# A change to a kernel

A Trainium2 kernel in raw Bass. Each change is traced through the code before it is run; then its result is given, and at the end why.

## The inputs

From the reference program:

~~~python
kernel_name = 'mk_conv_preact_d2_conv_nhwc128_1a83eb'
~~~

The reference program's inputs, by name, type and shape:

~~~text
x: float32 [4, 32, 128, 128]
L0_conv_norm1_w: float32 [1]
L0_conv_norm1_b: float32 [1]
L0_conv_Kcw: float32 [1, 32, 32, 17, 2]
L0_conv_Ksw: float32 [32, 1]
L0_conv_Qcw: float32 [1, 32, 32, 17, 2]
L0_conv_Qsw: float32 [32, 1]
L0_conv_Vcw: float32 [1, 32, 32, 17, 2]
L0_conv_Vsw: float32 [32, 1]
L0_conv_Pcw: float32 [32, 1, 64, 33, 2]
L0_conv_Psw: float32 [1, 32]
L0_conv_attn_w: float32 [1]
L0_conv_attn_b: float32 [1]
L0_conv_norm2_w: float32 [1]
L0_conv_norm2_b: float32 [1]
L0_conv_m0cw: float32 [1, 1, 64, 33, 2]
L0_conv_m0sw: float32 [1, 1]
L0_conv_m1cw: float32 [1, 1, 64, 33, 2]
L0_conv_m1sw: float32 [1, 1]
L0_conv_mon_w: float32 [1]
L0_conv_mon_b: float32 [1]
L1_conv_weight_real: float32 [32, 32, 128, 65]
L1_conv_weight_imag: float32 [32, 32, 128, 65]
~~~

## The kernel

This version passes the check below. Parts that the changes do not touch are left out, as marked.

~~~python
import math
import numpy as np
import concourse.bass as bass
from concourse import mybir
from contextlib import ExitStack
F32 = mybir.dt.float32
ALU = mybir.AluOpType
ACT = mybir.ActivationFunctionType
AX = mybir.AxisListType
NB, NT, NHD = 4, 32, 32
HH = WW = 128
NI = NB * NT
NG = 32
KW, KH = 33, 64
M2 = KW * KH
RW, RH = 17, 32
NUN = 3 * RW + 1
NCH = NUN // 4
GI = 8
NGRP = NI // GI
GPB = NT // GI
EPS = 1e-5
KWF = WW // 2 + 1
CB = 3
NBLK = KW // CB
# ... lines 26 to 37 stand in the diff
    n = np.arange(128)
    k = np.concatenate([np.arange(32), np.arange(-32, 0)])
    j = np.arange(KW)
    ph = 2 * np.pi * np.outer(n, k) / 128
    c["fh"] = np.concatenate([np.cos(ph), -np.sin(ph)], 1) / 128
    th = 2 * np.pi * np.outer(n, j) / 128
    c["fw1"] = np.stack([np.cos(th), -np.sin(th)], 2).reshape(128, -1) / 128
    c["fw2"] = np.stack([np.sin(th), np.cos(th)], 2).reshape(128, -1) / 128
    c["eh"] = np.concatenate([np.cos(ph).T, -np.sin(ph).T], 0)
# ... lines 47 to 76 left out
    for kw in range(KW):
# ... lines 78 to 85 left out
    r = list(k).index(-32)
    s[:, r] = 0
    s[:, 64 + r] = 0
    s[r, r] = 1
    c["ny"] = 64 * (s @ s.T)
    ka, kb = np.arange(65), np.arange(1, 64)
    c["qh"] = np.concatenate([np.cos(2 * np.pi * np.outer(n, ka) / 128), np.sin(2 * np.pi * np.outer(n, kb) / 128)], 1) / 128
# ... lines 93 to 106 stand in the diff
    shape = list(v.shape)
    shape[dim] = n
    return v.broadcast_to(shape)
class Chain:
    def __init__(self, eng, sem):
        self.eng, self.sem, self.n = eng, sem, 0
    def link(self, ins):
        self.n += 1
        ins.then_inc(self.sem, 1)
        self.eng.wait_ge(self.sem, self.n)
# ... lines 117 to 128 left out
def nth(b, u):
    return GPB // 2 * b + u // 2
def wait(eng, sem, value):
    if not (isinstance(value, int) and value <= 0):
        eng.wait_ge(sem, value)
def per_batch(eng, body):
    body(0)
    with eng.Fori(1, NB) as b:
        body(b)
def build(nc, a, c, out):
    x = a["x"].rearrange("b t h w -> (b t) h w")
    xf = x.rearrange("i h w -> i (h w)")
    xo = out.rearrange("b t h w -> (b t) h w")
    def dram(name, shape):
        return nc.dram_tensor(name, shape, F32, kind="Internal").ap()
    xs = dram("xs", (NI, 2 * KW, KH))
    xns = dram("xns", (NI, 3, M2))
# ... lines 146 to 154 stand in the diff
    def sems(name, n):
        return [sem(f"{name}_{i}") for i in range(n)]
    def sem(name):
        assert name not in names
        names.add(name)
        h = nc.alloc_semaphore(name=name)
# ... lines 161 to 166 left out
            def _(pool):
                for h in held:
                    pool.sem_clear(h)
        while held:
            nc.release_semaphore(held.pop())
    with top:
        def keep(name, shape):
            return top.enter_context(nc.sbuf_tensor(name, shape, F32))
# ... lines 175 to 191 left out
        pa = keep("pa", [128, KW, 2, KH])
# ... lines 193 to 201 left out
        with ExitStack() as p1:
            def sb(name, shape):
                return p1.enter_context(nc.sbuf_tensor(name, shape, F32))
            def pb(name, shape):
                return p1.enter_context(nc.psum_tensor(name, shape, F32))
            xd = sb("xd", [128, GPB, GI * WW])
            yb = sb("yb", [128, 2, 2, GI, KH])
            xst = sb("xst", [2 * KW, 2, GI, KH])
# ... lines 210 to 212 left out
            gs = sb("gs", [128, 4, NG])
# ... lines 214 to 226 left out
            rows = sb("rows", [128, 4, NHD])
# ... lines 228 to 232 left out
            pg = pb("pg", [128, 512])
            pw = pb("pw", [128, 512])
            s_x = sems("image_rows_loaded", 2)
            s_xd = sems("row_group_loaded", GPB)
            s_w = sem("weights_loaded")
# ... lines 238 to 249 left out
            s_col = sem("weight_columns_ready")
# ... lines 251 to 258 left out
            root = Root(sem("p1_root_asked"), sem("p1_root_given"))
# ... lines 260 to 262 left out
            def _(sp):
# ... lines 264 to 266 left out
                def load(b):
                    for u in range(GPB):
                        wait(sp, s_f1, GPB * b + u + 1 - GPB)
                        sp.dma_start(xd[:, u, :].rearrange("h (g w) -> h g w", g=GI),
                                     x[bass.ds((b * GPB + u) * GI, GI)].rearrange("g h w -> h g w")).then_inc(s_xd[u], 16)
# ... lines 272 to 279 left out
            def _(pool):
                def store(b):
# ... lines 282 to 290 left out
            def _(act):
                for n, t in kept:
                    act.dma_start(t[:, :], c[n]).then_inc(s_const, 16)
                for i, n in enumerate(SCALARS):
                    src = a["L0_conv_" + n]
# ... lines 296 to 298 left out
                for i, n in enumerate(("Ksw", "Qsw", "Vsw", "Psw")):
                    src = a["L0_conv_" + n]
# ... lines 301 to 315 left out
                def copy(b):
# ... lines 317 to 333 left out
            def _(pe):
# ... lines 335 to 361 left out
                def transform(b):
# ... lines 363 to 483 left out
            def sb(name, shape):
                return p2.enter_context(nc.sbuf_tensor(name, shape, F32))
            def pb(name, shape):
                return p2.enter_context(nc.psum_tensor(name, shape, F32))
# ... lines 488 to 500 left out
            at = sb("at", [128, NI])
# ... lines 502 to 553 left out
            def _(pool):
                pool.wait_ge(s_xn, 1)
                pool.wait_ge(s_xh, 1)
                nc.gpsimd.tensor_tensor(xsum[:, :, :], xt[:, :, 0, :], xt[:, :, 1, :], ALU.add).then_inc(s_sum, 1)
# ... lines 558 to 689 left out
            def sb(name, shape):
                return p3.enter_context(nc.sbuf_tensor(name, shape, F32))
            def pb(name, shape):
                return p3.enter_context(nc.psum_tensor(name, shape, F32))
# ... lines 694 to 770 left out
                def mix(t, u, turn):
                    wait(pe, s_mc, t - 1)
                    nc.tensor.matmul(pm[u][:, :], mt[:, :], xa[:, bass.ds(t * 512, 512)], start=True, stop=True).then_inc(s_mm, 1)
# ... lines 774 to 803 left out
        yall = keep("yall", [128, NI, WW])
        spec = ExitStack()
        tt = spec.enter_context(nc.sbuf_tensor("tt", [128, 2 * KW, NI], F32))
        fac = ExitStack()
# ... lines 808 to 849 left out
            def sb(name, shape):
                return p4.enter_context(nc.sbuf_tensor(name, shape, F32))
            def pb(name, shape):
                return p4.enter_context(nc.psum_tensor(name, shape, F32))
# ... lines 854 to 883 left out
            def _(sp):
                sp.dma_start(xt4, xs.rearrange("i m k -> i (m k)")).then_inc(s_ld, 16)
                src = a["L0_conv_m0cw"]
                sp.dma_start(mraw.rearrange("p h w r -> p (h w r)"), bass.AP(src.tensor, 0, [[0, 128], [1, 2 * M2]])).then_inc(s_mr, 16)
# ... lines 888 to 994 left out
        with ExitStack() as p5:
            def sb(name, shape):
                return p5.enter_context(nc.sbuf_tensor(name, shape, F32))
            def pb(name, shape):
                return p5.enter_context(nc.psum_tensor(name, shape, F32))
# ... lines 1000 to 1009 left out
            pi = pb("pi5", [128, GI * 128])
# ... lines 1011 to 1023 left out
            def _(sp):
                def load(b):
                    for u in range(GPB):
                        g = GPB * b + u
                        wait(sp, s_m5, g + 1 - GPB)
                        sp.dma_start(mg[:, u], mixr[:, bass.ds(g * GI, GI), :]).then_inc(s_mg[u], 16)
                per_batch(sp, load)
            @block.gpsimd
            def _(pool):
# ... lines 1033 to 1040 left out
                def store(b, u):
                    g = GPB * b + u
                    pool.wait_ge(s_e2, g + 1)
                    pool.dma_start(ys[bass.ds(g * GI, GI)].rearrange("i m k -> m i k"), yo[:, u]).then_inc(s_yo[u], 16)
                def body(b):
                    for u in range(GPB):
                        lagged(b, u, 0, stage)
                        lagged(b, u, 1, keep_hidden)
                        lagged(b, u, 2, store)
# ... lines 1050 to 1058 left out
            def _(pe):
# ... lines 1060 to 1073 left out
                def body(b):
# ... lines 1075 to 1085 left out
            def _(act):
                def rows_back(b, u):
# ... lines 1088 to 1105 left out
                def body(b):
                    for u in range(GPB):
                        lagged(b, u, 0, rows_back)
                        lagged(b, u, 1, forward_copy)
                        lagged(b, u, 0, gelu)
# ... lines 1111 to 1113 left out
            def _(dve):
                V = nc.vector
                def scale(b, u):
# ... lines 1117 to 1134 left out
                def body(b):
# ... lines 1136 to 1146 left out
        with ExitStack() as p6:
            def sb(name, shape):
                return p6.enter_context(nc.sbuf_tensor(name, shape, F32))
            def pb(name, shape):
                return p6.enter_context(nc.psum_tensor(name, shape, F32))
# ... lines 1152 to 1159 left out
            flat = tt[:, :, :].rearrange("p j i -> p (j i)")
# ... lines 1161 to 1163 left out
            ps = [pb(f"ptr6_{i}", [128, 512]) for i in range(2)]
            pbc = pb("pbc6", [128, 512])
            s_ld = sem("p6_loaded")
# ... lines 1167 to 1172 left out
            root = Root(sem("p6_root_asked"), sem("p6_root_given"))
            block = p6.enter_context(nc.Block())
            @block.sync
            def _(sp):
                sp.dma_start(flat[:, 0:2 * M2], ys.rearrange("i m k -> i (m k)")).then_inc(s_ld, 16)
                src = a["L0_conv_m1cw"]
                sp.dma_start(mraw.rearrange("p h w r -> p (h w r)"), bass.AP(src.tensor, 0, [[0, 128], [1, 2 * M2]])).then_inc(s_ld, 16)
# ... lines 1180 to 1251 left out
        fwd = ExitStack()
        y1 = fwd.enter_context(nc.sbuf_tensor("y1", [128, NI, 130], F32))
        en8 = fwd.enter_context(nc.sbuf_tensor("en8", [128, 2, NGRP], F32))
        spare = pa[:, :, :, :].rearrange("p w r h -> p (w r h)")[:, 0:4 * GI * WW]
        with ExitStack() as p7:
            def sb(name, shape):
                return p7.enter_context(nc.sbuf_tensor(name, shape, F32))
            def pb(name, shape):
                return p7.enter_context(nc.psum_tensor(name, shape, F32))
            mg, xn = (spare[:, v * 2 * GI * WW:(v + 1) * 2 * GI * WW].rearrange("p (u i w) -> p u i w", u=2, i=GI) for v in range(2))
# ... lines 1262 to 1265 left out
            pz = pb("pz7", [2 * KW, GI * 128])
            pi = pb("pi7", [128, GI * 128])
            pf = pb("pf7", [128, GI * 128])
            s_qh = sem("p7_matrix_loaded")
            s_mg = sems("p7_images_loaded", 2)
# ... lines 1271 to 1273 left out
            s_add, s_k = sem("layer0_output_ready"), sems("layer0_output_kept", 2)
# ... lines 1275 to 1279 left out
            def _(sp):
                sp.dma_start(qh[:, :], c["qh"]).then_inc(s_qh, 16)
                def load(b, u):
                    g = GPB * b + u
                    wait(sp, s_q7, g - 1)
                    sp.dma_start(mg[:, u % 2], mixr[:, bass.ds(g * GI, GI), :]).then_inc(s_mg[u % 2], 16)
                    sp.dma_start(xg[:, u % 2], xr7[:, bass.ds(g * GI, GI), :]).then_inc(s_mg[u % 2], 16)
                def body(b):
                    for u in range(GPB):
                        load(b, u)
                per_batch(sp, body)
            @block.gpsimd
            def _(pool):
                V = nc.gpsimd
                def scale(b, u):
                    g = GPB * b + u
                    pool.wait_ge(s_mg[u % 2], 32 * (nth(b, u) + 1))
                    V.tensor_tensor(mg[:, u % 2], mg[:, u % 2], bc(c2b[:, bass.ds(g * GI, GI)], 2, WW), ALU.mult).then_inc(s_m7, 1)
# ... lines 1298 to 1304 stand in the diff
                        lagged(b, u, 1, keep_output)
                per_batch(pool, body)
                keep_output(NB - 1, GPB - 1)
                for q in s_k:
                    pool.wait_ge(q, 16 * NGRP // 2)
            @block.tensor
            def _(pe):
# ... lines 1312 to 1319 left out
                def body(b):
# ... lines 1321 to 1327 left out
            def _(act):
                def stage(b, u):
                    g = GPB * b + u
                    wait(act, s_s1, g - 1)
                    act.activation(ts[:, u % 2], tt[:, :, bass.ds(g * GI, GI)], ACT.Copy).then_inc(s_ts, 1)
                def rows_back(b, u):
# ... lines 1334 to 1336 left out
                    act.activation(zs[:, u % 2], pz[:, :].rearrange("m (i h) -> m i h", i=GI), ACT.Copy).then_inc(s_z, 1)
                def forward_copy(b, u):
# ... lines 1339 to 1342 left out
                    act.activation(y1[:, bass.ds(g * GI, GI), 66:129], v[:, :, 65:128], ACT.Copy).then_inc(s_e1, 1)
# ... lines 1344 to 1346 left out
                    act.activation(sq7[:, 1, :, 0:63], y1[:, bass.ds(g * GI, GI), 66:129], ACT.Square, accum_out=en8[:, 1, bass.ds(g, 1)]).then_inc(s_sq7, 1)
                def body(b):
# ... lines 1349 to 1356 left out
                act.wait_ge(s_sq7, NGRP)
            @block.vector
            def _(dve):
                V = nc.vector
                V.memset(y1[:, :, 65:130:64], 0.0)
                def hidden(b, u):
                    g = GPB * b + u
                    wait(dve, s_f1, g - 1)
                    wait(dve, s_k[u % 2], 16 * nth(b, u))
                    dve.wait_ge(s_mg[u % 2], 32 * (nth(b, u) + 1))
                    V.tensor_tensor(xn[:, u % 2], yall[:, bass.ds(g * GI, GI), :], bc(c1b[:, bass.ds(g * GI, GI)], 2, WW), ALU.mult).then_inc(s_h7, 1)
                    dve.wait_ge(s_h7, g + 1)
                    V.tensor_tensor(xn[:, u % 2], xn[:, u % 2], xg[:, u % 2], ALU.add).then_inc(s_p7, 1)
                    dve.wait_ge(s_p7, g + 1)
                    dve.wait_ge(s_m7, g + 1)
                    V.tensor_tensor(xn[:, u % 2], xn[:, u % 2], mg[:, u % 2], ALU.add).then_inc(s_q7, 1)
                    dve.wait_ge(s_q7, g + 1)
                    dve.wait_ge(s_s2, g + 1)
                    V.tensor_tensor(xn[:, u % 2], xn[:, u % 2], pi[:, :].rearrange("h (i w) -> h i w", i=GI), ALU.add).then_inc(s_add, 1)
                def body(b):
                    for u in range(GPB):
                        hidden(b, u)
                per_batch(dve, body)
        with ExitStack() as p8:
            def sb(name, shape):
# ... lines 1382 to 1458 stand in the diff
                V = nc.vector
                ch.link(V.reduce_sum(mo[:, 0, :], y1[:, :, 0].rearrange("w (b i) -> w b i", b=NB), axis=AX.X))
                ch.link(V.tensor_tensor(sq[:, :, :], y1[:, :, 0:65:64], y1[:, :, 0:65:64], ALU.mult))
                ch.link(V.reduce_sum(en2[:, :, :], sq[:, :, :].rearrange("w (b i) k -> w b k i", b=NB), axis=AX.X))
                ch.link(V.reduce_sum(mo[:, 1, :], en8[:, 0, :].rearrange("w (b q) -> w b q", b=NB), axis=AX.X))
                ch.link(V.reduce_sum(enb[:, :], en8[:, 1, :].rearrange("w (b q) -> w b q", b=NB), axis=AX.X))
                ch.link(V.tensor_tensor(mo[:, 1, :], mo[:, 1, :], enb[:, :], ALU.add))
                ch.link(V.tensor_scalar(mo[:, 1, :], mo[:, 1, :], 2.0, None, ALU.mult))
# ... lines 1467 to 1699 stand in the diff
def kernel(**inputs):
    import numpy as _np
    import concourse.bacc as _bacc
    from concourse import mybir as _mybir
    from concourse.bass_utils import run_bass_kernel_spmd as _run
# ... lines 1705 to 1717 left out
~~~

## The check

Each version is built for the chip and then run in the instruction-level simulator with its race detector on. The run must end, and the outputs must be finite and agree with the reference within bounds. A version can fail by a data race, a semaphore race, a deadlock, NaN or inf, wrong values, a read of memory that it has not written, or a refusal by the build. The simulator fills memory that was never written with NaN and refuses most reads of bytes that still belong to an earlier tile. The race detector takes semaphore waits and drains, with what follows from them, as order. Queue order serves between TensorE's matmuls and transposes, except in the row-tile case below; on another engine it does not order a compute instruction's write after an earlier compute instruction's read, whatever the distance. It also counts as data races, when nothing orders them, two engines on one PSUM bank and 32-partition quadrant, reads included; two matmuls from different row tiles of one tiling mode into one bank and quadrant; and two Pool instructions in which different Q7 cores both read or both write the same 16 partitions, the cores being counted from each operand's start partition. A wait on an engine's compute instruction covers its earlier compute instructions. Most reads of SBUF or PSUM bytes last written under another tensor's name are refused, padding included.

## Change 1, to the kernel above

~~~diff
--- before.py
+++ after.py
@@ -26,12 +26,10 @@
 MB = CB * KH
 PB = 4
 NCK = NHD // PB
-SL = 4
-NSLAB = HH // 2 // SL
+SL = 2
+NCHK = HH // 2 // SL
 SM = SL * KWF
-CKW = 13
-NCHK = KWF // CKW
-NRING = 4
+NP = HH // 2
 SCALARS = ["norm1_w", "norm1_b", "attn_w", "attn_b", "norm2_w", "norm2_b", "m0sw", "m1sw", "mon_w", "mon_b"]
 def constants():
     c = {}
@@ -93,14 +91,23 @@
     kf = np.arange(KWF)
     tf = 2 * np.pi * np.outer(n, kf) / 128
     cc, ss = np.cos(tf) / 128, np.sin(tf) / 128
-    c["wa"] = np.concatenate([cc, -ss], 1)
-    c["wb8"] = np.concatenate([-ss, -cc], 1)
-    slot = np.concatenate([np.arange(64), np.arange(-64, 0)])
-    ps = 2 * np.pi * np.outer(slot, n) / 128
-    c["ec"] = np.cos(ps)
-    c["es"] = -np.sin(ps)
-    wf = np.where((kf == 0) | (kf == 64), 1.0, 2.0)[:, None]
-    c["cf"] = np.concatenate([wf * np.cos(tf).T, -wf[1:64] * np.sin(tf).T[1:64]], 0)
+    c["wide"] = np.concatenate([ss, cc, -ss, -cc], 1)
+    th1 = 2 * np.pi * np.outer(np.arange(1, 65), n) / 128
+    even, odd = np.cos(th1), -np.sin(th1)
+    flip = (-1.0) ** n
+    even[62], odd[62] = (1 + flip) / 2, (1 - flip) / 2
+    t63 = 2 * np.pi * 63 * n / 128
+    even[63], odd[63] = np.cos(t63), -np.sin(t63)
+    c["eo"] = np.concatenate([even, odd], 0)
+    cf = np.zeros((4, 32, 128))
+    for f in range(4):
+        for m in range(16):
+            kw = 4 * m + f
+            wf = 1.0 if kw == 0 else 2.0
+            cf[f, m] = wf * np.cos(2 * np.pi * kw * n / 128)
+            cf[f, 16 + m] = -wf * np.sin(2 * np.pi * kw * n / 128)
+    cf[0, 16] = np.cos(np.pi * n)
+    c["cf"] = cf.reshape(128, 128)
     return {k2: np.ascontiguousarray(v, dtype=np.float32) for k2, v in c.items()}
 def bc(ap, dim, n):
     v = ap.unsqueeze(dim)
@@ -146,9 +153,7 @@
     wv = dram("wv", (PB, NBLK, NCK, 3, MB))
     mixd = dram("mixd", (NI, HH, WW))
     ys = dram("ys", (NI, 2 * KW, KH))
-    x1s = dram("x1s", (HH, NT, NB, 2 * KWF))
-    os_ = dram("os_", (HH, NT, NB, 2 * KWF))
-    x1d = dram("x1d", (HH, NI, WW))
+    os_ = dram("os_", (HH, 4, NT, NB * 32))
     top = ExitStack()
     names, held = set(), []
     POOL_TRANSFERS = ("mixed_images_stored_0", "mixed_images_stored_1", "spectrum_stored_0", "spectrum_stored_1")
@@ -1298,7 +1303,7 @@
                 def keep_output(b, u):
                     g = GPB * b + u
                     pool.wait_ge(s_add, g + 1)
-                    pool.dma_start(x1d[:, bass.ds(g * GI, GI), :], xn[:, u % 2]).then_inc(s_k[u % 2], 16)
+                    pool.dma_start(yall[:, bass.ds(g * GI, GI), :], xn[:, u % 2]).then_inc(s_k[u % 2], 16)
                 def body(b):
                     for u in range(GPB):
                         lagged(b, u, 0, scale)
@@ -1382,77 +1387,219 @@
                 return p8.enter_context(nc.sbuf_tensor(name, shape, F32))
             def pb(name, shape):
                 return p8.enter_context(nc.psum_tensor(name, shape, F32))
-            yg = spare.rearrange("p (u i k) -> p u i k", u=2, i=GI)
+            flat = tt[:, :, :].rearrange("p j i -> p (j i)")
+            wsl = [flat[:, v * NT * SM:(v + 1) * NT * SM].rearrange("p (o m) -> p o m", o=NT) for v in range(2)]
+            XS = 2 * NB * SL * 2 * KWF
+            pflat = pa[:, :, :, :].rearrange("p w r h -> p (w r h)")
+            xsl = [pflat[:, v * XS:(v + 1) * XS].rearrange("p (z b q c w) -> p z b q c w", z=2, b=NB, q=SL, c=2) for v in range(2)]
             sq = sb("sq8", [128, NI, 2])
             en2 = sb("en8b", [128, NB, 2])
             enb = sb("en8c", [128, NB])
             mo = sb("mo8", [128, 2, NB])
-            gs = sb("gs8", [128, 5, NB])
-            xst = sb("xst8", [128, 2, GI, 2 * KWF])
-            wa, wb8 = (sb(n, [128, 2 * KWF]) for n in ("wa", "wb8"))
+            gs = sb("gs8", [128, 3, NB])
+            wide = sb("wide", [128, 4 * KWF])
+            wbat = sb("wbat", [128, NB, 4 * KWF])
             gmean = sb("gmean", [128, 128])
-            px = [pb(f"px8_{i}", [128, 3 * 512]) for i in range(2)]
-            pg = pb("pg8", [128, 512])
-            s_ld = sem("p8_matrices_loaded")
-            s_ws = sems("weight_slab_loaded", 3)
-            wsl0 = tt[:, :, :].rearrange("p j i -> p (j i)")[:, 0:NT * SM].rearrange("p (o m) -> p o m", o=NT)
-            def load_weights(eng, p, dst, s, done):
-                row0 = (64 if p == 0 else 0) + SL * s
+            eo, cf = sb("eo", [128, 128]), sb("cf", [128, 128])
+            cols = sb("cols", [128, 2, 4, 2, NI])
+            osl = sb("osl", [128, 2, 2, SL, NB, 32])
+            neg = sb("neg", [128, 2, SL, NB, 2, 17])
+            od = flat[:, 0:GPB * 1024].rearrange("p (u f m) -> p u f m", u=GPB, f=4)
+            zz = flat[:, GPB * 1024:GPB * 1024 + 2048].rearrange("p (u j h) -> p u j h", u=2, j=GI)
+            px = [pb(f"px8_{i}", [128, 1024]) for i in range(2)]
+            po = [pb(f"po8_{i}", [128, 1024]) for i in range(2)]
+            s_ld, s_eo = sem("p8_matrices_loaded"), sem("inverse_matrices_loaded")
+            s_v8, s_mo8, s_gm8 = sem("p8_vector_steps"), sem("p8_moments_ready"), sem("p8_group_moments_ready")
+            root = Root(sem("p8_root_asked"), sem("p8_root_given"))
+            s_b0, s_wb = sem("row0_less_mean"), sem("scaled_matrices_ready")
+            s_w = sems("weight_chunk_loaded", 2)
+            s_col, s_sp = sem("chunk_columns_copied"), sem("chunk_spectrum_done")
+            s_xa, s_xd = sem("upper_rows_copied"), sem("lower_rows_copied")
+            s_zero = sem("chunk_buffers_cleared")
+            s_ms, s_nc, s_oc, s_pt8 = sem("chunk_mixed"), sem("lower_mixed_copied"), sem("mixed_chunk_paired"), sem("p8_pair_steps")
+            s_os = sems("mixed_chunk_stored", 2)
+            s_od, s_h, s_hc = sems("pair_spectra_loaded", GPB), sem("last_rows_done"), sem("last_rows_copied")
+            s_px, s_fin, s_st = sem("last_pixels_done"), sem("output_ready"), sem("output_stored")
+            block = p8.enter_context(nc.Block())
+            xob = xo.rearrange("(b o) h w -> h b o w", b=NB)
+            yb = yall[:, :, :].rearrange("h (b o) w -> h b o w", b=NB)
+            def load_weights(eng, p, c_):
+                u = c_ % 2
+                if p == 1:
+                    row0, step = HH // 2 - SL * (c_ + 1), 1
+                elif c_ < NCHK - 1:
+                    row0, step = HH // 2 + 1 + SL * c_, 1
+                else:
+                    row0, step = HH // 2, HH // 2 - 1
                 for r, w in enumerate((a["L1_conv_weight_real"], a["L1_conv_weight_imag"])):
                     q = slice(64 * p + 32 * r, 64 * p + 32 * r + 32)
-                    eng.dma_start(dst[q], bass.AP(w.tensor, row0 * KWF, [[NT * HH * KWF, NT], [HH * KWF, NT], [1, SM]])).then_inc(done, 16)
-            s_v8, s_mo8, s_gm8, s_rt8 = sem("p8_vector_steps"), sem("p8_moments_ready"), sem("p8_group_moments_ready"), sem("p8_scales_ready")
-            s_sc8, s_yg = sem("p8_group_scaled"), sem("p8_group_normed")
-            root = Root(sem("p8_root_asked"), sem("p8_root_given"))
-            s_w8, s_p8, s_st8 = sem("p8_w_transform_done"), sem("p8_spectrum_copied"), sems("layer1_spectrum_stored", 2)
-            block = p8.enter_context(nc.Block())
+                    if step == 1:
+                        src, dst = bass.AP(w.tensor, row0 * KWF, [[NT * HH * KWF, NT], [HH * KWF, NT], [1, SM]]), wsl[u][q]
+                    else:
+                        src = bass.AP(w.tensor, row0 * KWF, [[NT * HH * KWF, NT], [HH * KWF, NT], [step * KWF, SL], [1, KWF]])
+                        dst = wsl[u][q].rearrange("p o (q w) -> p o q w", q=SL)
+                    eng.dma_start(dst, src).then_inc(s_w[u], 16)
             @block.sync
             def _(sp):
-                for t, n in ((wa, "wa"), (wb8, "wb8"), (gmean, "gmean")):
+                for t, n in ((gmean, "gmean"), (wide, "wide")):
                     sp.dma_start(t[:, :], c[n]).then_inc(s_ld, 16)
-                for p in range(2):
-                    load_weights(sp, p, wsl0, 0, s_ws[0])
-                def store(b):
+                for c_ in range(NCHK):
+                    wait(sp, s_ms, c_ - 1)
+                    load_weights(sp, 0, c_)
+                for t, n in ((eo, "eo"), (cf, "cf")):
+                    sp.dma_start(t[:, :], c[n]).then_inc(s_eo, 16)
+                for q in s_os:
+                    sp.wait_ge(q, 32 * NCHK // 2)
+                def load(b, u):
+                    g = GPB * b + u
+                    wait(sp, s_h, g + 1 - GPB)
+                    sp.dma_start(od[:, u], os_[:, :, bass.ds(2 * g, 2), :].rearrange("s f o m -> s f (o m)")).then_inc(s_od[u], 16)
+                def store(b, u):
+                    g = GPB * b + u
+                    sp.wait_ge(s_fin, g + 1)
+                    for i in range(NB):
+                        sp.dma_start(xob[:, i, bass.ds(2 * g, 2), :], yb[:, i, bass.ds(2 * g, 2), :]).then_inc(s_st, 16)
+                def body(b):
                     for u in range(GPB):
-                        g = GPB * b + u
-                        sp.wait_ge(s_p8, g + 1)
-                        sp.dma_start(x1s[:, u * GI:(u + 1) * GI, bass.ds(b, 1)].rearrange("s i b w -> s (i b) w"), xst[:, u % 2]).then_inc(s_st8[u % 2], 16)
-                per_batch(sp, store)
-                for q in s_st8:
-                    sp.wait_ge(q, 16 * NGRP // 2)
+                        lagged(b, u, 0, load)
+                        lagged(b, u, 3, store)
+                per_batch(sp, body)
+                for k in (3, 2, 1):
+                    store(NB - 1, GPB - k)
+                sp.wait_ge(s_st, 16 * NB * NGRP)
+            @block.gpsimd
+            def _(pool):
+                y1v = y1[:, :, :].rearrange("w i (s k) -> w k s i", s=2)
+                def columns(c_):
+                    u = c_ % 2
+                    wait(pool, s_sp, c_ - 1)
+                    if c_ < NCHK:
+                        near = y1v[:, SL * c_ + 1:SL * c_ + 3]
+                        if c_ == NCHK - 1:
+                            pool.wait_ge(s_b0, 1)
+                        nc.gpsimd.tensor_copy(cols[:, u, 0:2], near if c_ < NCHK - 1 else y1v[:, 0:64:63])
+                        nc.gpsimd.tensor_copy(cols[:, u, 2:4], near).then_inc(s_col, 1)
+                    else:
+                        nc.gpsimd.memset(cols[:, u, 0, 0, 0:1], 0.0).then_inc(s_col, 1)
+                def store(c_):
+                    u = c_ % 2
+                    pool.wait_ge(s_oc, c_ + 3)
+                    n = NT * 4 * NB * 32
+                    for e in range(2):
+                        pool.dma_start(bass.AP(os_.tensor, (NP * e + SL * c_) * n, [[NB * 32, 128], [n, SL], [1, NB * 32]]),
+                                       osl[:, u, e].rearrange("p q b m -> p q (b m)")).then_inc(s_os[u], 16)
+                columns(0)
+                columns(1)
+                for c_ in range(NCHK):
+                    columns(c_ + 2)
+                    store(c_)
+                for q in s_os:
+                    pool.wait_ge(q, 32 * NCHK // 2)
             @block.tensor
             def _(pe):
-                pe.wait_ge(s_ld, 48)
+                pe.wait_ge(s_ld, 32)
                 pe.wait_ge(s_mo8, 1)
-                nc.tensor.matmul(pg[:, 0:2 * NB], gmean[:, :], mo[:, :, :].rearrange("p a b -> p (a b)"), start=True, stop=True).then_inc(s_gm8, 1)
-                def transform(b):
+                nc.tensor.matmul(po[0][:, 0:2 * NB], gmean[:, :], mo[:, :, :].rearrange("p a b -> p (a b)"), start=True, stop=True).then_inc(s_gm8, 1)
+                pe.wait_ge(s_wb, 1)
+                def spectrum(c_, u):
+                    pe.wait_ge(s_col, c_ + 1)
+                    for q in range(SL):
+                        for j in range(2):
+                            for s in range(2):
+                                for p in range(2):
+                                    for half in range(2):
+                                        b = 2 * half + j
+                                        at = KWF if s == 0 else (2 * KWF if p == 0 else 0)
+                                        o = 512 * q + 2 * KWF * j
+                                        g = 32 * (2 * p + half)
+                                        m = nc.tensor.matmul(px[u][g:g + 32, o:o + 2 * KWF], cols[:, u, q if p == 0 else 3 - q, s, 32 * b:32 * b + 32],
+                                                             wbat[:, b, at:at + 2 * KWF], start=(s == 0), stop=(s == 1))
+                    m.then_inc(s_sp, 1)
+                def mix(c_, u, turn):
+                    pe.wait_ge(s_w[u], 64 * (turn + 1))
+                    pe.wait_ge(s_xa, c_ + 1)
+                    pe.wait_ge(s_xd, c_ + 1)
+                    pe.wait_ge(s_oc, c_ + 1)
+                    for q in range(SL):
+                        for kw in range(KWF):
+                            g, m = kw % 4, kw // 4
+                            e = nc.tensor.matmul(po[u][32 * g:32 * g + 32, 512 * q + 16 * m:512 * q + 16 * m + 16],
+                                                 wsl[u][:, :, q * KWF + KWF - 1 - kw], xsl[u][:, :, :, q, :, kw], start=True, stop=True)
+                    e.then_inc(s_ms, 1)
+                spectrum(0, 0)
+                spectrum(1, 1)
+                pe.wait_ge(s_zero, 2)
+                with pe.Fori(0, NCHK // 2) as i:
+                    for u in range(2):
+                        mix(2 * i + u, u, i)
+                        spectrum(2 * i + u + 2, u)
+                pe.wait_ge(s_eo, 32)
+                def rows_back(b, u):
+                    g = GPB * b + u
+                    pe.wait_ge(s_od[u], 16 * (b + 1))
+                    wait(pe, s_hc, g - 1)
+                    for j in range(GI):
+                        o = 128 * (j % 2) + 32 * (j // 2)
+                        for f in range(4):
+                            m = nc.tensor.matmul(px[u % 2][32 * f:32 * f + 32, 128 * j:128 * j + 128], od[:, u, f, o:o + 32], eo[:, :], start=True, stop=True)
+                    m.then_inc(s_h, 1)
+                def pixels(b, u):
+                    g = GPB * b + u
+                    pe.wait_ge(s_hc, g + 1)
+                    wait(pe, s_fin, g - 1)
+                    for j in range(GI):
+                        m = nc.tensor.matmul(po[u % 2][:, 128 * j:128 * j + 128], zz[:, u % 2, j, :], cf[:, :], start=True, stop=True)
+                    m.then_inc(s_px, 1)
+                def body(b):
                     for u in range(GPB):
-                        g = GPB * b + u
-                        pe.wait_ge(s_yg, g + 1)
-                        wait(pe, s_p8, g - 1)
-                        for i in range(GI):
-                            o = 512 * (i // 3) + 130 * (i % 3)
-                            dst = px[u % 2][:, o:o + 130]
-                            src = yg[:, u % 2, i]
-                            nc.tensor.matmul(dst, src[:, 0:128], wa[:, :], start=True, stop=False)
-                            m = nc.tensor.matmul(dst, src[:, 128:256], wb8[:, :], start=False, stop=True)
-                        m.then_inc(s_w8, 1)
-                per_batch(pe, transform)
+                        lagged(b, u, 0, rows_back)
+                        lagged(b, u, 1, pixels)
+                per_batch(pe, body)
+                pixels(NB - 1, GPB - 1)
+            def spectrum_rows(c_, p, half):
+                u = c_ % 2
+                g = 32 * (2 * p + half)
+                src = px[u][g:g + 32, :].rearrange("i (q x) -> i q x", q=SL)[:, :, 0:4 * KWF].rearrange("i q (b c w) -> i b q c w", b=2, c=2)
+                re, im = (xsl[u][64 * p + 32 * r:64 * p + 32 * r + 32, p, 2 * half:2 * half + 2] for r in range(2))
+                return src, re, im
+            def mixed(c_):
+                v = po[c_ % 2][:, :].rearrange("p (q x) -> p q x", q=SL)[:, :, 0:16 * 17]
+                return v.rearrange("p q (w z b c) -> p q z b c w", z=2, b=NB, c=2)
             @block.scalar
             def _(act):
+                load_weights(act, 1, 0)
+                load_weights(act, 1, 1)
                 root.serve(act, nc.scalar, gs[:, 2, :])
-                act.wait_ge(s_rt8, 1)
-                def norm(b):
+                act.wait_ge(s_zero, 2)
+                def rows(c_):
+                    act.wait_ge(s_sp, c_ + 1)
+                    wait(act, s_ms, c_ - 1)
+                    for half in range(2):
+                        src, re, im = spectrum_rows(c_, 0, half)
+                        for b in range(2):
+                            act.activation(re[:, b].rearrange("i q c w -> i q (c w)"), src[:, b].rearrange("i q c w -> i q (c w)"), ACT.Copy)
+                        act.activation(im[:, :, :, 0], src[:, :, :, 1], ACT.Copy)
+                        m = act.activation(im[:, :, :, 1], src[:, :, :, 0], ACT.Copy, scale=-1.0)
+                    m.then_inc(s_xa, 1)
+                rows(0)
+                rows(1)
+                for c_ in range(NCHK):
+                    act.wait_ge(s_ms, c_ + 1)
+                    if c_ + 2 < NCHK:
+                        load_weights(act, 1, c_ + 2)
+                    act.wait_ge(s_oc, c_ + 1)
+                    act.activation(neg[:, c_ % 2].rearrange("p q b c w -> p q (b c) w"), mixed(c_)[:, :, 1].rearrange("p q b c w -> p q (b c) w"), ACT.Copy).then_inc(s_nc, 1)
+                    if c_ + 2 < NCHK:
+                        rows(c_ + 2)
+                def rows_copy(b, u):
+                    g = GPB * b + u
+                    act.wait_ge(s_h, g + 1)
+                    wait(act, s_px, g - 1)
+                    act.activation(zz[:, u % 2], px[u % 2][:, :].rearrange("k (j e) -> k j e", j=GI), ACT.Copy).then_inc(s_hc, 1)
+                def body(b):
                     for u in range(GPB):
-                        g = GPB * b + u
-                        wait(act, s_w8, g - 1)
-                        for at, first, row in ((0, 0, 2), (64, 1, 2), (128, 65, 2), (192, 66, 4)):
-                            m = act.activation(yg[:, u % 2, :, at:at + 64], y1[:, bass.ds(g * GI, GI), first:first + 64], ACT.Copy, scale=gs[:, row, b:b + 1])
-                        m.then_inc(s_sc8, 1)
-                        act.wait_ge(s_sc8, g + 1)
-                        act.activation(yg[:, u % 2, :, 0:1], yg[:, u % 2, :, 0:1], ACT.Identity, bias=gs[:, 3, b:b + 1]).then_inc(s_yg, 1)
-                for b in range(NB):
-                    norm(b)
+                        rows_copy(b, u)
+                per_batch(act, body)
             @block.vector
             def _(dve):
                 ch = Chain(dve, s_v8)
@@ -1467,233 +1614,72 @@
                 ch.link(V.tensor_tensor(mo[:, 1, :], mo[:, 1, :], en2[:, :, 0], ALU.subtract))
                 ch.link(V.tensor_tensor(mo[:, 1, :], mo[:, 1, :], en2[:, :, 1], ALU.add))
                 V.tensor_scalar(mo[:, :, :], mo[:, :, :], 1.0 / NT, None, ALU.mult).then_inc(s_mo8, 1)
+                for v in range(2):
+                    V.memset(xsl[v][64:128, 0], 0.0)
+                    V.memset(xsl[v][0:64, 1], 0.0).then_inc(s_zero, 1)
+                for v in range(2):
+                    V.memset(po[v][:, :].rearrange("p (q x) -> p q x", q=SL)[:, :, 256:272], 0.0).then_inc(s_oc, 1)
                 dve.wait_ge(s_gm8, 1)
-                ch.link(V.tensor_copy(gs[:, 0:2, :], pg[:, 0:2 * NB].rearrange("p (a b) -> p a b", a=2)))
+                ch.link(V.tensor_copy(gs[:, 0:2, :], po[0][:, 0:2 * NB].rearrange("p (a b) -> p a b", a=2)))
                 ch.link(V.tensor_tensor(gs[:, 2, :], gs[:, 0, :], gs[:, 0, :], ALU.mult))
                 ch.link(V.tensor_tensor(gs[:, 2, :], gs[:, 1, :], gs[:, 2, :], ALU.subtract))
                 root.rsqrt(dve, ch, V, gs[:, 2, :], gs[:, 2, :])
-                ch.link(V.tensor_scalar(gs[:, 4, :], gs[:, 2, :], -1.0, None, ALU.mult))
-                ch.link(V.tensor_tensor(gs[:, 3, :], gs[:, 0, :], gs[:, 2, :], ALU.mult))
-                V.tensor_scalar(gs[:, 3, :], gs[:, 3, :], -1.0, None, ALU.mult).then_inc(s_rt8, 1)
-                def copy(b):
-                    for u in range(GPB):
-                        g = GPB * b + u
-                        dve.wait_ge(s_w8, g + 1)
-                        wait(dve, s_st8[u % 2], 16 * nth(b, u))
-                        for q in range(3):
-                            n = min(3, GI - 3 * q)
-                            m = V.tensor_copy(xst[:, u % 2, 3 * q:3 * q + n, :],
-                                              px[u % 2][:, 512 * q:512 * q + 130 * n].rearrange("s (i w) -> s i w", i=n))
-                        m.then_inc(s_p8, 1)
-                per_batch(dve, copy)
-        fwd.close()
-        fac.close()
-        with ExitStack() as p9:
-            def sb(name, shape):
-                return p9.enter_context(nc.sbuf_tensor(name, shape, F32))
-            def pb(name, shape):
-                return p9.enter_context(nc.psum_tensor(name, shape, F32))
-            wsl = [wsl0] + [sb(f"wsl{i}", [128, NT, SM]) for i in (1, 2)]
-            xsl1 = pa[:, :, :, :].rearrange("p w r h -> p (w r h)")[:, 0:2 * NB * 2 * SM]
-            xsl = [sb("xsl0", [128, SL, 2, NB, 2 * KWF]),
-                   xsl1.rearrange("p (q v b w) -> p q v b w", v=2, b=NB, q=SL)]
-            oslv = yall[:, :, :].rearrange("p i w -> p (i w)")[:, 0:2 * SL * 2 * NB * 2 * KWF]
-            oslv = oslv.rearrange("p (u q v b w) -> p u q v b w", u=2, q=SL, v=2, b=NB)
-            osl = [oslv[:, i] for i in range(2)]
-            po = [pb(f"po9_{i}", [128, 1024]) for i in range(NRING)]
-            s_xl, s_os = sems("spectrum_slab_loaded", 2), sems("mixed_slab_stored", 2)
-            s_ms, s_oc = sem("chunk_mixed"), sem("chunk_copied")
-            s_rot = sem("rotated_rows_ready")
-            s_free = sem("slab_buffers_cleared")
-            block = p9.enter_context(nc.Block())
-            @block.sync
-            def _(sp):
-                def load(s):
-                    u = s % 2
-                    wait(sp, s_ms, NCHK * (s - 1))
-                    sp.dma_start(xsl[u][0:32, :, 0].rearrange("i q b w -> i q (b w)"),
-                                 x1s[SL * s:SL * s + SL].rearrange("s i b w -> i s (b w)")).then_inc(s_xl[u], 16)
+                dve.wait_ge(s_ld, 32)
+                V.tensor_tensor(wbat[:, :, :], bc(wide[:, :], 1, NB), bc(gs[:, 2, :], 2, 4 * KWF), ALU.mult).then_inc(s_wb, 1)
+                y0 = y1[:, :, 0].rearrange("w (b i) -> w b i", b=NB)
+                V.tensor_tensor(y0, y0, bc(gs[:, 0, :], 2, NT), ALU.subtract).then_inc(s_b0, 1)
+                dve.wait_ge(s_zero, 2)
+                def rows(c_):
+                    dve.wait_ge(s_sp, c_ + 1)
+                    wait(dve, s_ms, c_ - 1)
+                    for half in range(2):
+                        src, re, im = spectrum_rows(c_, 1, half)
+                        for b in range(2):
+                            V.tensor_copy(re[:, b].rearrange("i q c w -> i q (c w)"), src[:, b].rearrange("i q c w -> i q (c w)"))
+                        V.tensor_copy(im[:, :, :, 0], src[:, :, :, 1])
+                        m = V.tensor_scalar(im[:, :, :, 1], src[:, :, :, 0], -1.0, None, ALU.mult)
+                    m.then_inc(s_xd, 1)
+                pt8 = Chain(dve, s_pt8)
+                def pairs(c_):
+                    u = c_ % 2
+                    dve.wait_ge(s_nc, c_ + 1)
+                    wait(dve, s_os[u], 32 * (c_ // 2))
+                    last = c_ == NCHK - 1
+                    v = mixed(c_)
                     for q in range(SL):
-                        sp.dma_start(xsl[u][64:96, q, 1].rearrange("i b w -> i (b w)"),
-                                     x1s[HH - 1 - SL * s - q].rearrange("i b w -> i (b w)")).then_inc(s_xl[u], 16)
-                load(0)
-                load_weights(sp, 0, wsl[1], 1, s_ws[1])
-                load(1)
-                load_weights(sp, 0, wsl[2], 2, s_ws[2])
-                for s in range(2, NSLAB):
-                    load(s)
-                    if s < NSLAB - 1:
-                        load_weights(sp, 0, wsl[(s + 1) % 3], s + 1, s_ws[(s + 1) % 3])
-            @block.scalar
-            def _(act):
-                load_weights(act, 1, wsl[1], 1, s_ws[1])
-                load_weights(act, 1, wsl[2], 2, s_ws[2])
-                for s in range(2, NSLAB - 1):
-                    act.wait_ge(s_ms, NCHK * (s - 1))
-                    load_weights(act, 1, wsl[(s + 1) % 3], s + 1, s_ws[(s + 1) % 3])
-            @block.gpsimd
-            def _(pool):
-                nc.gpsimd.memset(xsl[1][0:64, :, 1], 0.0)
-                nc.gpsimd.memset(xsl[1][64:128, :, 0], 0.0).then_inc(s_free, 1)
-                for s in range(NSLAB):
-                    u = s % 2
-                    pool.wait_ge(s_oc, NCHK * (s + 1))
+                        P, N = v[:, q, 0], neg[:, u, q if last else 1 - q]
+                        E, O = (osl[:, u, e, q].rearrange("p b (c w) -> p b c w", c=2) for e in range(2))
+                        flat_in = [t[:, :, :, 0:16].rearrange("p b c w -> p (b c) w") for t in (P, N)]
+                        flat_out = [t.rearrange("p b c w -> p (b c) w") for t in (E, O)]
+                        m = V.tensor_tensor(flat_out[0], flat_in[0], flat_in[1], ALU.add)
+                        if last and q == 0:
+                            m = V.tensor_tensor(flat_out[1], flat_in[0], flat_in[1], ALU.subtract)
+                        else:
+                            V.tensor_tensor(O[:, :, 0], P[:, :, 1, 0:16], N[:, :, 1, 0:16], ALU.subtract)
+                            m = V.tensor_tensor(O[:, :, 1], N[:, :, 0, 0:16], P[:, :, 0, 0:16], ALU.subtract)
+                    pt8.link(m)
                     for q in range(SL):
-                        for p in range(2):
-                            pool.dma_start(os_[64 * p + SL * s + q].rearrange("o b w -> o (b w)"),
-                                           osl[u][q:128:SL, q, p].rearrange("p b w -> p (b w)")).then_inc(s_os[u], 16)
-                for q in s_os:
-                    pool.wait_ge(q, 16 * 2 * SL * NSLAB // 2)
-            @block.tensor
-            def _(pe):
-                pe.wait_ge(s_free, 2)
-                for s in range(NSLAB):
-                    u, n = s % 2, s % 3
-                    pe.wait_ge(s_ws[n], 64 * (s // 3 + 1))
-                    pe.wait_ge(s_rot, s + 1)
-                    for j in range(NCHK):
-                        t = NCHK * s + j
-                        wait(pe, s_oc, t + 1 - NRING)
-                        for k in range(CKW):
-                            kw = CKW * j + k
-                            w = wsl[n][:, 0, KWF - 1 - kw:KWF - kw]
-                            rows = bass.AP(w.tensor, w.offset, [list(w.ap[0]), [KWF, NT * SL]])
-                            x = xsl[u][:, 0, 0, 0, kw:kw + 1]
-                            mov = bass.AP(x.tensor, x.offset, [list(x.ap[0]), [2 * KWF, SL * 2 * NB], [KWF, 2]])
-                            m = nc.tensor.matmul(po[t % NRING][:, 64 * k:64 * k + 64], rows, mov, start=True, stop=True)
-                        m.then_inc(s_ms, 1)
-            @block.vector
-            def _(dve):
-                V = nc.vector
-                V.memset(xsl[0][0:64, :, 1], 0.0)
-                V.memset(xsl[0][64:128, :, 0], 0.0).then_inc(s_free, 1)
-                def rotate(s):
-                    u = s % 2
-                    dve.wait_ge(s_xl[u], 16 * (1 + SL) * (s // 2 + 1))
-                    for p in range(2):
-                        top, low = xsl[u][64 * p:64 * p + 32, :, p], xsl[u][64 * p + 32:64 * p + 64, :, p]
-                        V.tensor_scalar(low[:, :, :, KWF:2 * KWF], top[:, :, :, 0:KWF], -1.0, None, ALU.mult)
-                        m = V.tensor_copy(low[:, :, :, 0:KWF], top[:, :, :, KWF:2 * KWF])
-                    m.then_inc(s_rot, 1)
-                def copy(s, j):
-                    t, u = NCHK * s + j, s % 2
-                    dve.wait_ge(s_ms, t + 1)
-                    if j == 0:
-                        wait(dve, s_os[u], 16 * 2 * SL * (s // 2))
-                    v = po[t % NRING][:, 0:64 * CKW].rearrange("p (k m c) -> p c m k", m=SL * 2 * NB, c=2)
-                    o = osl[u][:, :, :, :, :].rearrange("p q v b w -> p (q v b) w")
-                    if j == 0:
-                        V.tensor_copy(o[:, :, 0:2 * KWF:2 * KWF - 1].rearrange("p m c -> p c m"), v[:, :, :, 0])
-                    k0 = 1 if j == 0 else 0
-                    first = CKW * j + k0
-                    dst = o[:, :, first:first + 1]
-                    dst = bass.AP(dst.tensor, dst.offset, [list(dst.ap[0]), [KWF - 1, 2], [2 * KWF, SL * 2 * NB], [1, CKW - k0]])
-                    m = V.tensor_copy(dst, v[:, :, :, k0:])
+                        P, N = v[0:32, q, 0], neg[0:32, u, q if last else 1 - q]
+                        V.tensor_tensor(osl[0:32, u, 0, q, :, 16], P[:, :, 0, 16], N[:, :, 0, 16], ALU.add)
+                        c = 0 if last and q == 0 else 1
+                        m = V.tensor_tensor(osl[0:32, u, 1, q, :, 16], P[:, :, c, 16], N[:, :, c, 16], ALU.subtract)
                     m.then_inc(s_oc, 1)
-                rotate(0)
-                rotate(1)
-                for s in range(NSLAB):
-                    for j in range(NCHK):
-                        copy(s, j)
-                    if s + 2 < NSLAB:
-                        rotate(s + 2)
-        spec.close()
-        with ExitStack() as p10:
-            def sb(name, shape):
-                return p10.enter_context(nc.sbuf_tensor(name, shape, F32))
-            def pb(name, shape):
-                return p10.enter_context(nc.psum_tensor(name, shape, F32))
-            od = sb("od", [128, GPB, GI, 2 * KWF])
-            res = sb("res", [128, GPB, GI, WW])
-            ob = sb("ob", [128, 2, GI, 128])
-            zz = sb("zz", [128, 2, GI, 128])
-            ec, es, cf = sb("ec", [128, 128]), sb("es", [128, 128]), sb("cf", [128, 128])
-            pz = [pb(f"pz10_{i}", [128, 1024]) for i in range(2)]
-            pi = [pb(f"pi10_{i}", [128, 1024]) for i in range(2)]
-            s_cl = sem("p10_matrices_loaded")
-            s_od, s_ob, s_h, s_hc = sems("p10_spectra_loaded", GPB), sem("p10_second_parts_ready"), sem("p10_rows_done"), sem("p10_rows_copied")
-            s_w, s_fin, s_st = sem("p10_pixels_done"), sem("output_ready"), sems("output_stored", GPB)
-            s_res = sems("layer0_output_loaded", GPB)
-            block = p10.enter_context(nc.Block())
-            @block.sync
-            def _(sp):
-                def load(b, u):
-                    g = GPB * b + u
-                    wait(sp, s_h, g + 1 - GPB)
-                    sp.dma_start(od[:, u], os_[:, u * GI:(u + 1) * GI, bass.ds(b, 1)].rearrange("s i b w -> s (i b) w")).then_inc(s_od[u], 16)
-                    wait(sp, s_st[u], 16 * b)
-                    sp.dma_start(res[:, u], x1d[:, bass.ds(g * GI, GI), :]).then_inc(s_res[u], 16)
-                def store(b, u):
-                    g = GPB * b + u
-                    sp.wait_ge(s_fin, g + 1)
-                    sp.dma_start(xo.rearrange("i h w -> h i w")[:, bass.ds(g * GI, GI), :], res[:, u]).then_inc(s_st[u], 16)
-                for t, n in ((ec, "ec"), (es, "es"), (cf, "cf")):
-                    sp.dma_start(t[:, :], c[n]).then_inc(s_cl, 16)
-                def body(b):
-                    for u in range(GPB):
-                        lagged(b, u, 0, load)
-                        lagged(b, u, 3, store)
-                per_batch(sp, body)
-                for k in (3, 2, 1):
-                    store(NB - 1, GPB - k)
-                for q in s_st:
-                    sp.wait_ge(q, 16 * NB)
-            @block.tensor
-            def _(pe):
-                pe.wait_ge(s_cl, 48)
-                def rows_back(b, u):
-                    g = GPB * b + u
-                    pe.wait_ge(s_od[u], 16 * (b + 1))
-                    pe.wait_ge(s_ob, g + 1)
-                    wait(pe, s_hc, g - 1)
-                    for j in range(GI):
-                        nc.tensor.matmul(pz[u % 2][:, 128 * j:128 * j + 128], od[:, u, j, 0:128], ec[:, :], start=True, stop=False)
-                        m = nc.tensor.matmul(pz[u % 2][:, 128 * j:128 * j + 128], ob[:, u % 2, j, :], es[:, :], start=False, stop=True)
-                    m.then_inc(s_h, 1)
-                def pixels(b, u):
-                    g = GPB * b + u
-                    pe.wait_ge(s_hc, g + 1)
-                    wait(pe, s_fin, g - 1)
-                    for j in range(GI):
-                        m = nc.tensor.matmul(pi[u % 2][:, 128 * j:128 * j + 128], zz[:, u % 2, j, :], cf[:, :], start=True, stop=True)
-                    m.then_inc(s_w, 1)
-                def body(b):
-                    for u in range(GPB):
-                        lagged(b, u, 0, rows_back)
-                        lagged(b, u, 1, pixels)
-                per_batch(pe, body)
-                pixels(NB - 1, GPB - 1)
-            @block.scalar
-            def _(act):
-                def second(b, u):
-                    g = GPB * b + u
-                    act.wait_ge(s_od[u], 16 * (b + 1))
-                    wait(act, s_h, g - 1)
-                    act.activation(ob[:, u % 2, :, 0:1], od[:, u, :, 129:130], ACT.Copy)
-                    act.activation(ob[:, u % 2, :, 1:65], od[:, u, :, 65:129], ACT.Copy)
-                    act.activation(ob[:, u % 2, :, 65:128], od[:, u, :, 1:64], ACT.Copy, scale=-1.0).then_inc(s_ob, 1)
-                def rows_copy(b, u):
-                    g = GPB * b + u
-                    act.wait_ge(s_h, g + 1)
-                    wait(act, s_w, g - 1)
-                    act.activation(zz[:, u % 2], pz[u % 2][:, :].rearrange("k (j e) -> k j e", j=GI), ACT.Copy).then_inc(s_hc, 1)
-                def body(b):
-                    for u in range(GPB):
-                        lagged(b, u, 0, second)
-                        lagged(b, u, 1, rows_copy)
-                per_batch(act, body)
-                rows_copy(NB - 1, GPB - 1)
-            @block.vector
-            def _(dve):
-                V = nc.vector
+                rows(0)
+                rows(1)
+                for c_ in range(NCHK):
+                    pairs(c_)
+                    if c_ + 2 < NCHK:
+                        rows(c_ + 2)
                 def body(b):
                     for u in range(GPB):
                         g = GPB * b + u
-                        dve.wait_ge(s_w, g + 1)
-                        dve.wait_ge(s_res[u], 16 * (b + 1))
-                        y = res[:, u]
-                        V.tensor_tensor(y, y, pi[u % 2][:, :].rearrange("h (i w) -> h i w", i=GI), ALU.add).then_inc(s_fin, 1)
+                        dve.wait_ge(s_px, g + 1)
+                        y = yb[:, :, bass.ds(2 * g, 2), :]
+                        V.tensor_tensor(y, y, po[u % 2][:, :].rearrange("h (b o w) -> h b o w", b=NB, o=2), ALU.add).then_inc(s_fin, 1)
                 per_batch(dve, body)
+        fwd.close()
+        fac.close()
+        spec.close()
 _INS = ["x"] + ["L0_conv_" + n for n in (
     "norm1_w", "norm1_b", "Kcw", "Ksw", "Qcw", "Qsw", "Vcw", "Vsw", "Pcw", "Psw", "attn_w", "attn_b",
     "norm2_w", "norm2_b", "m0cw", "m0sw", "m1cw", "m1sw", "mon_w", "mon_b")] + ["L1_conv_weight_real", "L1_conv_weight_imag"]
~~~

### Trace

1. Hunks in order.
- Constants: SL=2, NCHK=32, SM=130, NP=64. New tables `wide`, `eo`, `cf`.
- DRAM: `x1s` and `x1d` go; `os_` becomes (128,4,32,128).
- p7 `keep_output`: the Pool DMA now writes `xn` into `yall` (SBUF).
- p8, p9 and p10 merge into one block. Views: `wsl`, `od`, `zz` on `tt`; `xsl` on `pa`. New SBUF: `wide`, `wbat`, `cols`, `osl`, `neg`. PSUM: `px` and `po`, 2×1024 each. New semaphores throughout.
- The final add is done in place in `yall`; one `s_st` counts the stores.

2. p7 DMA into `yall`. Does it race the DVE read of `yall` group g? Pool waits `s_add >= g+1`, incremented by a later DVE instruction than that read, so it is ordered. `xn` reuse is held by `wait(dve, s_k[u % 2], 16 * nth(b, u))`.

3. Space.
- PSUM: four tiles of 2 banks fill the 8 banks exactly.
- `wsl` needs 2×32×130 = 8320 of 66×128 = 8448 elements; `od` plus `zz` need 6144.
- `xsl` needs 2×2080 = 4160 of 4224.
- New SBUF in floats: `cols` 2048, `osl` 1024, `neg` 544, `wbat` 1040, `wide` 260, `eo`/`cf` 256, against the removed `xst` of 2080. Growth is about 11 KiB; the total cannot be formed because the `keep` lines are left out.

4. `po[0]` at start. PE writes `po[0][:, 0:8]` (the `gmean` matmul) after `pe.wait_ge(s_mo8, 1)`; this is bank 0 of `po[0]`, all quadrants.
- On DVE, the instruction carrying `.then_inc(s_mo8, 1)` is followed by four `xsl` memsets.
- Then comes `V.memset(po[v][:, :].rearrange(...)[:, :, 256:272], 0.0)`. For v=0 and q=0 this writes columns 256..271, which lie in bank 0 (columns 0..511), on partitions 0..127.
- `dve.wait_ge(s_gm8, 1)` comes only after both memsets.

Is the matmul ordered against this memset?
- Memset after matmul: the DVE's waits before it are its chain `s_v8` waits, none on PE work in this block.
- Matmul after memset: PE waits on `s_ld` and `s_mo8`. `s_mo8` fires on an earlier DVE instruction and covers only instructions before it.

Neither direction is ordered. The Trainium skill, "PSUM — Partial Sum Buffer", states that two engines on one bank × quadrant collide even on disjoint columns, and the check counts such a pair as a data race. In the old code the matmul went to its own `pg`, which DVE touched only after `s_gm8`. This is a TensorE write and a VectorE write on one bank with nothing between them.

5. The DVE read of `po[0][:, 0:8]` follows `s_gm8`. `mix(0)` overwrites that bank after `s_xd >= 1`, which comes from a later DVE instruction, so the read is covered.

6. Column staging, `s_col`/`s_sp`.
- `columns(c_)` waits `s_sp >= c_-1`, meaning spectrum c_-2 has read slot u.
- 34 calls match 34 spectra: 2 + 32, indices 0..33. Calls 32 and 33 only memset, and those spectra read old but written `cols`.
- `y1v[:, k]` covers columns k and 65+k. Column 65 is zeroed by `V.memset(y1[:, :, 65:130:64], 0.0)`.
- The column-0 read at c_=31 waits `s_b0`.
- Both Pool copies start at partition 0 on every operand, so each core stays on its own 16 partitions.

7. `px` reuse. `spectrum(c+2)` follows `mix(c)`, which waits `s_xa` and `s_xd >= c+1`, so the readers of `px[u]` are done. ACT reads quadrants 0 and 1 (p=0) and DVE reads quadrants 2 and 3 (p=1), so they share no quadrant. Accumulation: for each quadrant and bank, s=0 starts and s=1 stops before j=1 starts at column 130, so no open group is cleared.

8. `s_oc` counting. The memsets give 1 and 2, and `pairs(c)` gives c+3.
- `mix(c)` waits c+1: `mix(0)` waits the `po[0]` memset, `mix(1)` the `po[1]` memset, `mix(2)` `pairs(0)`, and `mix(31)` waits 32, which is `pairs(29)`. Each is the last user of that slot, except the `po[0]` memset: the DVE read of `po[0][:, 0:8]` comes after it and is covered by `s_xd` (step 5).
- `pairs` waits `s_nc >= c+1`, so the ACT read of `po[u]` precedes the DVE read; no two-reader conflict arises.
- The ACT write of `neg[c%2]` waits `s_oc >= c+1`, which is `pairs(c-2)`.
- kw=64 writes columns 256..271 on quadrant 0 only; the memset fills the other three for the `neg` copy.

9. Weights. `s_w[u]` gets 2 DMAs from SP and 2 from ACT per chunk, 64 in all, and `mix` waits `64 * (turn + 1)`. The next loads wait `s_ms >= c_-1` on SP and `s_ms >= c_+1` on ACT for chunk c_+2, so they cannot fill an earlier count. Rows stay in bounds: p=0 reaches 65+60+1 = 126, and the last chunk reads rows 64 and 127.

10. Stores to `os_`. Each chunk adds 32 on `s_os[u]`, and the DVE waits `32 * (c_ // 2)` before rewriting `osl`. SP sees 32, 64, ... 512 and waits for the final 512. In `pairs`, the column-16 overwrite follows `pt8.link(m)`.

11. Deadlock? Pool's `columns(c+2)` needs spectrum c, and `store(c)` needs `pairs(c)`. `pairs(c)` needs `mix(c)`, which needs `rows(c)`, spectrum c and spectrum c+1 in queue order. `columns(c+1)` was issued before `store(c-1)`. The chain advances, with no cycle.

12. Last phase.
- `od` overlays `wsl` and is loaded after `s_os` reaches 512, which follows `mix(31)` through `pairs(31)`.
- `zz` is written after `s_h`, which is PE work later than all mixes.
- `rows_back` overwrites `px` behind the dummy spectra on the same queue.
- `pixels` into `po` follows `s_od`, which follows `pairs(31)`.
- `s_st` has a single wait at 16×4×16 = 1024, the full count.
- `lagged` is left out, so its details are not traced.

13. Values. The arithmetic of the paired rows, the reversed `kw` index and the `eo`/`cf` layout is not verified in full; any error there would show only at the end of the run. The moving operand `xsl[u][:, :, :, q, :, kw]` has three free dims (z, b, c), with z and b mergeable. The Trainium skill does not say more that would refuse it.

14. Weighing. A refusal for SBUF space stays possible but cannot be shown from the printed lines. Once built, the first fault met is step 4: the `gmean` matmul into bank 0 of `po[0]` and the DVE memset of columns 256..271 in that bank have no wait in either direction. The missing order does not depend on the schedule, and it comes at the opening of p8, ahead of any value comparison. The forecast is a PSUM bank data race.

Verdict before the run: it fails with a data race (chance of passing: 10 in 100).

### Result

The version failed with a data race.

~~~text
PsumBankConflict: PSUM bank conflict (core 0): PE WRITE(po8_0) and the earlier DVE WRITE(po8_0) both use PSUM bank 4, partitions 0-31, and nothing orders them: the earlier instruction is DVE instruction #581 and engine PE is only synchronized with DVE instructions through #576.
Prior Instruction I-6820 : DVE Memset out=[dt.float32@po8_0_set+256:[[1024, 128], [512, 2], [1, 16]]] mode=Const constant=0  update:S[mixed_chunk_paired]++1
Current Instruction I-5469 :  PE Matmult wait:S[p8_moments_ready]>=1 out=[dt.float32@po8_0_set:[[1024, 128], [1, 8]]] in=[dt.float32@mo8_set:[[8, 128], [1, 8]], dt.float32@gmean_set:[[128, 128], [1, 128]]] start_tensor_calc=True stop_tensor_calc=True tile_size=(128, 128) tile_position=(0, 0)  update:S[p8_group_moments_ready]++1
  Fi
~~~

## Trying a fix

Step 4 of the trace found this fault. The current PE Matmult writing columns 0 to 7 of `po8_0` is unordered with earlier DVE Memset #581 from column 256, both in PSUM bank 4; PE knows DVE only through #576, via `p8_moments_ready`. The message's end is cut.

~~~diff
--- before.py
+++ after.py
@@ -1618,7 +1618,7 @@
                     V.memset(xsl[v][64:128, 0], 0.0)
                     V.memset(xsl[v][0:64, 1], 0.0).then_inc(s_zero, 1)
+                dve.wait_ge(s_gm8, 1)
                 for v in range(2):
                     V.memset(po[v][:, :].rearrange("p (q x) -> p q x", q=SL)[:, :, 256:272], 0.0).then_inc(s_oc, 1)
-                dve.wait_ge(s_gm8, 1)
                 ch.link(V.tensor_copy(gs[:, 0:2, :], po[0][:, 0:2 * NB].rearrange("p (a b) -> p a b", a=2)))
                 ch.link(V.tensor_tensor(gs[:, 2, :], gs[:, 0, :], gs[:, 0, :], ALU.mult))
~~~

With `dve.wait_ge(s_gm8, 1)` ahead, both memsets follow the matmul's completion. They still give `s_oc` its counts 1 and 2 before any `pairs`, and the matmul needs only `s_ld` and `s_mo8`, so no cycle or new space arises. The main risk is a second fault that the early stop hid, in the chunk loop, the stores or the values; a recount of the row pairing and waits found none. Chance of passing: 77 in 100.

The patched version passed the check.

The pass confirms the new order: the matmul needs only `s_ld` and `s_mo8`, and both `po` memsets now follow `dve.wait_ge(s_gm8, 1)`. The patch cures the fault and keeps the merged block. It gives up the overlap of the memsets with the matmul; for `po[1]`, which the matmul does not touch, that is more order than the fault needs. The patched version was not run on a chip.

## Why change 1 failed

The deciding rule is stated by the check and by the Trainium skill, "PSUM — Partial Sum Buffer": two engines may not use one bank and quadrant at once, even on disjoint columns. Before the change the matmul wrote its own tile `pg`, which no memset touched.

A chip is exposed too (not run): where the two overlap in time, that page gives a `PSUM_COLLISION` error, status 1004, and a mostly dropped VectorE write.

The trace in hindsight. Step 4 decided it. The figures that step 3 lists give 12.1 KiB by themselves, and its 11 KiB holds once the removed `wa` and `wb8`, which it does not name, are taken off too. The SBUF total in step 3 rested on left-out lines; the build doubt of steps 3, 13 and 14 is settled, since the version built and ran. The patched version passed, which settles the values doubt of step 13 and step 12's untraced `lagged` for the simulator.

To carry over. When a merge of phases moves a matmul output into a PSUM tile that VectorE or ScalarE also reads or writes, compute the bank and quadrant of both accesses and look for order between them, direct or through a chain of waits: the matmul behind a wait on the other engine's access or a later compute instruction of that engine, or that access behind a wait on the matmul or a later TensorE matmul or transpose. Disjoint columns of one bank do not separate them.
